# A change to a kernel

A Trainium2 kernel in Tile. Each change is traced through the code before it is run; then its result is given, and at the end why.

## The inputs

The reference program's inputs, by name, type and shape:

~~~text
x: float32 [4, 512, 256]
ctx_1024: float32 [4, 512, 256]
g_xattn: float32 [2]
g_ffn: float32 [2]
L0_xattn_wq: float32 [256, 256]
L0_xattn_bq: float32 [256]
L0_xattn_wk: float32 [256, 256]
L0_xattn_bk: float32 [256]
L0_xattn_wv: float32 [256, 256]
L0_xattn_bv: float32 [256]
L0_xattn_wo: float32 [256, 256]
L0_xattn_bo: float32 [256]
L0_xattn_pos_bias: float32 [512, 512]
L0_xattn_gamma: float32 [256]
L0_xattn_beta: float32 [256]
L0_xattn_w1: float32 [256, 1024]
L0_xattn_b1: float32 [1024]
L0_xattn_w2: float32 [1024, 256]
L0_xattn_b2: float32 [256]
L0_ffn_w_router: float32 [8, 256]
L0_ffn_w1_stack: float32 [8, 256, 256]
L0_ffn_w2_stack: float32 [8, 256, 256]
L0_ffn_ws1: float32 [512, 256]
L0_ffn_ws2: float32 [256, 512]
L1_xattn_Wq: float32 [256, 256]
L1_xattn_Wk: float32 [256, 256]
L1_xattn_Wv: float32 [256, 256]
L1_xattn_gru_wih: float32 [768, 256]
L1_xattn_gru_whh: float32 [768, 256]
L1_xattn_gru_bih: float32 [768]
L1_xattn_gru_bhh: float32 [768]
L1_xattn_slot_norm_w: float32 [256]
L1_xattn_input_norm_w: float32 [256]
L1_ffn_router_w: float32 [8, 256]
L1_ffn_gate_w: float32 [8, 256, 512]
L1_ffn_gate_b: float32 [8, 512]
L1_ffn_up_w: float32 [8, 256, 512]
L1_ffn_up_b: float32 [8, 512]
L1_ffn_down_w: float32 [8, 512, 256]
L1_ffn_down_b: float32 [8, 256]
~~~

## The kernel

This version passes the check below. Parts that the changes do not touch are left out, as marked.

~~~python
from contextlib import ExitStack
import concourse.bass as bass
import concourse.tile as tile
from concourse import mybir
from concourse.masks import make_identity
from concourse._compat import with_exitstack
FP = mybir.dt.float32
AF = mybir.ActivationFunctionType
ALU = mybir.AluOpType
AX = mybir.AxisListType
P = 128
B, T, D = 4, 512, 256
NT = T // P
ND = D // P
H = 1024
NH = H // P
E = 8
FS = 512
FF = 512
NFF = FF // P
WIN = 64
ITERS = 3
N = B * T
BLK = 256
KB = BLK // P
CAP = N
# ... lines 27 to 33 stand in the diff
FAR = 4 * N
AWAY = 4 * ROWS
I32 = mybir.dt.int32
ROW_VECS = ["bv", "bo", "gamma", "beta", "b2"]
ROW_W = len(ROW_VECS) * D + 4
COL_VECS = {
    "bq": 2, "bk": 2, "b1": NH, "snw": 2, "inw": 2, "bih": 6, "bhh": 6,
    "gate_b": E * NFF, "up_b": E * NFF,
}
COL_AT = {}
_at = 0
for _k, _n in COL_VECS.items():
    COL_AT[_k] = _at
    _at += _n
COL_W = _at
@with_exitstack
def flamingo_kernel(
    ctx: ExitStack, tc: tile.TileContext,
    x, cx, rows, cols, wqkvo, pos_bias, w1, w2,
    router0, w1_stack, w2_stack, ws1, ws2,
    wqkv1, wih, whh,
    router1, gate_w, up_w, down_w, down_b, out,
):
    nc = tc.nc
    PSUM = bass.MemoryType.PSUM
    const = ctx.enter_context(tc.tile_pool(name="const", bufs=1))
    wst = ctx.enter_context(tc.tile_pool(name="wst", bufs=5))
    small = ctx.enter_context(tc.tile_pool(name="small", bufs=4))
    ps_mm = ctx.enter_context(tc.tile_pool(name="ps_mm", bufs=4, space=PSUM))
    ps_tr = ctx.enter_context(tc.tile_pool(name="ps_tr", bufs=2, space=PSUM))
    ps_tok = ctx.enter_context(tc.tile_pool(name="ps_tok", bufs=2, space=PSUM))
    def mm_tile():
        return ps_mm.tile([P, T], FP, tag="mm", name="mm")
    def tr_tile():
        return ps_tr.tile([P, T], FP, tag="tr", name="tr")
    def tok_tile():
        return ps_tok.tile([P, 2, D], FP, tag="tok", name="tok")
    def chunked(w):
        return w.rearrange("(n p) f -> p n f", p=P)
    def load_w(name, *parts):
        n = sum(w.shape[0] // P for w in parts)
        f = parts[0].shape[1]
        t = wst.tile([P, n, f], FP, tag="w", name=name)
        at = 0
        for w in parts:
            k = w.shape[0] // P
            nc.sync.dma_start(out=t[:, at : at + k, :], in_=chunked(w))
            at += k
        return t
    xs, cs = [], []
    for b in range(B):
        xt = const.tile([P, NT, D], FP, tag=f"x{b}", name=f"x{b}")
        ct = const.tile([P, NT, D], FP, tag=f"c{b}", name=f"c{b}")
        xs.append(xt)
        cs.append(ct)
    def load_tokens(b):
        nc.sync.dma_start(out=xs[b], in_=chunked(x[b]))
        nc.sync.dma_start(out=cs[b], in_=chunked(cx[b]))
    half = NT // 2
    for g in range(2):
        part = slice(g * half, (g + 1) * half)
        nc.sync.dma_start(out=xs[0][:, part, :], in_=chunked(x[0])[:, part, :])
    nc.sync.dma_start(out=cs[0], in_=chunked(cx[0]))
    wqkvo_t = wst.tile([P, 4 * ND, D], FP, tag="w", name="wqkvo_t")
    for g in range(2):
        part = slice(g * 2 * ND, (g + 1) * 2 * ND)
        nc.sync.dma_start(out=wqkvo_t[:, part, :], in_=chunked(wqkvo)[:, part, :])
    col_t = const.tile([P, COL_W], FP, tag="cols", name="col_t")
    nc.scalar.dma_start(out=col_t, in_=cols)
    gcol = const.tile([P, 2, ND], FP, tag="gcol", name="gcol")
    row_t = const.tile([P, ROW_W], FP, tag="rows", name="row_t")
    ident = const.tile([P, P], FP, tag="ident", name="ident")
    make_identity(nc, ident)
    ones = const.tile([P, P], FP, tag="ones", name="ones")
    nc.gpsimd.memset(ones, 1.0)
# ... lines 109 to 123 left out
    def row_b(name, n=NT):
        return row(name).unsqueeze(1).to_broadcast([P, n, D])
# ... lines 126 to 149 left out
    full = iota("full", [[0, E], [BLK, E]], [P, E, E])
    slot = iota("slot", [[1, NBLK], [0, E]], [P, NBLK, E])
# ... lines 152 to 157 left out
    dram = ctx.enter_context(tc.tile_pool(name="dram", bufs=1, space=bass.MemoryType.DRAM))
    zero = const.tile([P, W1], FP, tag="zero", name="zero")
    nc.gpsimd.memset(zero, 0.0)
    sorted_x = dram.tile([ROWS, D], FP, tag="sorted_x", name="sorted_x")
    sorted_x1 = dram.tile([ROWS, W1], FP, tag="sorted_x1", name="sorted_x1")
    sorted_y = dram.tile([NBLK * BLK, D], FP, tag="sorted_y", name="sorted_y")
# ... lines 164 to 171 left out
    def clear(rows, width):
        for at, n in [(h, 1024) for h in range(0, E * CAP, 1024)] + [(E * CAP, BLK)]:
            nc.sync.dma_start(
                out=rows[at : at + n, :].rearrange("(p k) d -> p k d", p=P),
                in_=zero[:, :width].unsqueeze(1).to_broadcast([P, n // P, width]),
# ... lines 177 to 220 left out
    class Experts:
        def __init__(self, name, rows, rw, norm_eps, gate):
            self.name, self.rw, self.norm_eps, self.gate = name, rw, norm_eps, gate
            self.xs, self.ys = rows, sorted_y
# ... lines 225 to 236 left out
        def choose(self, lp):
# ... lines 238 to 243 left out
            def bc(a):
                return a.unsqueeze(2).to_broadcast(shape)
            def pick(hot, src, mx, tag):
                cand = s8(tag + "c")
                nc.vector.tensor_tensor(cand, src, bc(mx), ALU.is_equal)
                nc.vector.tensor_tensor(
                    cand, cand, rev.unsqueeze(1).to_broadcast(shape), ALU.mult
# ... lines 251 to 267 left out
            both = small.tile([P, NT + 1, E], FP, tag="both", name="both", bufs=2)
# ... lines 269 to 290 left out
            self.w.append(w)
            self.hots.append(hots)
            self.picked.append(both)
        def count(self):
# ... lines 295 to 297 left out
            for i in range(1, NT + 1):
                nc.tensor.matmul(
                    pp[:, i * E :], ones, flat[:, : (NT + 1 - i) * E],
# ... lines 301 to 303 left out
        def locate(self, pp):
            b = len(self.row)
            rows_at = small.tile([P, NT + 1, E], FP, tag="rows_at", name="rows_at", bufs=2)
            nc.vector.tensor_tensor(
                rows_at, pp.rearrange("p (a b) -> p a b", b=E),
                self.base.unsqueeze(1).to_broadcast([P, NT + 1, E]), ALU.add,
# ... lines 310 to 320 left out
            at = small.tile([P, 2 * NT], I32, tag="at", name="at", bufs=2)
            nc.vector.tensor_copy(at, row)
            self.row.append(row)
            return at
        def scatter(self, xn, at, tiles, last=False):
            for i in tiles:
                for k in range(2):
# ... lines 328 to 333 left out
                    tc.declare_no_dep(
                        ins.ins, group=self.name, reason="rows of other tokens"
                    )
                    tc.add_to_no_dep_group(self.name, ins.ins)
                    if last:
                        tc.declare_no_dep(ins.ins, group="early", reason="rows of full blocks")
# ... lines 340 to 347 left out
        def compare(self, n, op, name):
            more = small.tile([P, E, E], FP, tag="s88", name="more")
            nc.vector.tensor_tensor(more, n.unsqueeze(2).to_broadcast([P, E, E]), full, op)
            return self.sum8(more, name)
        def begun(self):
            return self.compare(self.rows_taken(), ALU.is_gt, "count")
        def upto(self, count):
            before = small.tile([P, E, E], FP, tag="s88", name="before")
            nc.vector.tensor_tensor(
                before, count.unsqueeze(1).to_broadcast([P, E, E]), upto, ALU.mult
            )
            return self.sum8(before, "ends")
        def plan(self, name, slots, ends, step, first=None):
            past = small.tile([P, NBLK, E], FP, tag="past", name="past", bufs=1)
            past = past[:, :slots, :]
            nc.vector.tensor_tensor(
                past, slot[:, :slots, :], ends.unsqueeze(1).to_broadcast([P, slots, E]), ALU.is_ge
# ... lines 365 to 367 left out
            nc.vector.tensor_tensor(
                past, past, step.unsqueeze(1).to_broadcast([P, slots, E]), ALU.mult
            )
            start = small.tile([P, NBLK], FP, tag="start", name="start", bufs=1)
# ... lines 372 to 374 left out
            if first is not None:
                nc.vector.tensor_scalar(start, start, first, None, ALU.add)
            nc.vector.tensor_scalar(start, start, float(BLK), None, ALU.mult)
            nc.vector.scalar_tensor_tensor(start, who, float(CAP), start, ALU.mult, ALU.add)
            tab = const.tile([P, 3, slots], I32, tag=f"tab{name}", name=f"tab{name}")
            nc.vector.tensor_copy(tab[:, 2, :], who)
            nc.vector.tensor_scalar(tab[:, 0, :], who, float(E - 1), None, ALU.min)
            nc.vector.tensor_scalar(tab[:, 1, :], start, float(ROWS - BLK), None, ALU.min)
            return tab, who
        def blocks(self):
            count = self.begun()
            ends = self.upto(count)
            self.tab, _ = self.plan(self.name, NBLK, ends, count)
            self.shift = shift = const.tile([P, E], FP, tag="shift", name="shift")
            nc.vector.tensor_tensor(shift, ends, count, ALU.subtract)
            nc.vector.scalar_tensor_tensor(
                shift, shift, float(BLK), region, ALU.mult, ALU.subtract
            )
        def place(self, b):
            shape = [P, 2 * NT, E]
            by = small.tile(shape, FP, tag="by", name="by", bufs=2)
            nc.vector.tensor_tensor(
                by, self.hots[b].rearrange("p k a b -> p (k a) b"),
                self.shift.unsqueeze(1).to_broadcast(shape), ALU.mult,
            )
            off = small.tile([P, 2 * NT], FP, tag="off", name="off", bufs=2)
            nc.vector.tensor_reduce(off, by, AX.X, ALU.add)
            back = const.tile([P, 2 * NT], I32, tag=f"back{b}", name=f"back{b}")
            nc.vector.tensor_tensor(back, off, self.row[b], ALU.add)
            self.back.append(back)
        def early(self):
            n = self.rows_taken()
            nc.vector.tensor_scalar(n, n, float(BLK), None, ALU.subtract)
            fulls = self.compare(n, ALU.is_ge, "count")
            ends = self.upto(fulls)
            taken = const.tile([P, E], FP, tag="taken", name="taken")
            nc.vector.tensor_tensor(taken, fulls, ends, ALU.subtract)
            nc.vector.tensor_scalar(taken, taken, float(EARLY), 0.0, ALU.add, ALU.max)
            nc.vector.tensor_tensor(taken, taken, fulls, ALU.min)
            self.taken = taken
            self.done = const.tile([P, E], FP, tag="done", name="done")
            nc.vector.scalar_tensor_tensor(
                self.done, taken, float(BLK), region, ALU.mult, ALU.add
            )
            return self.plan("early", EARLY, self.upto(taken), taken)
        def late(self):
            count = self.begun()
            left = small.tile([P, E], FP, tag="left", name="left")
            nc.vector.tensor_tensor(left, count, self.taken, ALU.subtract)
            step = small.tile([P, E], FP, tag="step", name="step")
            nc.vector.tensor_copy(step, count)
            nc.vector.tensor_tensor(
                step[:, : E - 1], step[:, : E - 1], self.taken[:, 1:], ALU.subtract
            )
            return self.plan(
                "late", NBLK - EARLY, self.upto(left), step, first=self.taken[:, 0:1]
            )
        def label_rows(self, xr, b):
            row = self.row[b]
            nc.vector.tensor_copy(xr[:, :, AT_2 + 1], row[:, :NT])
            nc.vector.tensor_tensor(
                xr[:, :, AT_DIFF + 1], row[:, NT:], row[:, :NT], ALU.subtract
            )
        def label(self, xr, b):
            hots, w = self.hots[b], self.w[b]
            nc.vector.tensor_copy(xr[:, :, AT_2], w[:, 1, :])
            nc.vector.tensor_tensor(xr[:, :, AT_DIFF], w[:, 0, :], w[:, 1, :], ALU.subtract)
            nc.vector.tensor_scalar(xr[:, :, AT_TOKEN], token, float(b * T), None, ALU.add)
            which = small.tile([P, 2, NT, E], FP, tag="which", name="which", bufs=2)
            for k in range(2):
                nc.vector.tensor_tensor(
                    which[:, k], hots[:, k], number.unsqueeze(1).to_broadcast([P, NT, E]),
                    ALU.mult,
                )
            nc.vector.tensor_reduce(xr[:, :, AT_2 + 2], which[:, 0], AX.X, ALU.add)
            second = small.tile([P, NT], FP, tag="second", name="second", bufs=2)
            nc.vector.tensor_reduce(second, which[:, 1], AX.X, ALU.add)
            nc.vector.tensor_tensor(
                xr[:, :, AT_DIFF + 2], second, xr[:, :, AT_2 + 2], ALU.subtract
            )
        def block(self, s, tab=None):
            tab = self.tab if tab is None else tab
            sp = [mybir.EngineType.SP]
            why = "a sum of eight zeros and ones, bounded by min"
            e = nc.values_load(
                tab[0:1, 0, s : s + 1], engines=sp, min_val=0, max_val=E - 1,
                skip_runtime_bounds_check_because=why,
            )
            at = nc.values_load(
                tab[0:1, 1, s : s + 1], engines=sp, min_val=0, max_val=ROWS - BLK,
# ... lines 465 to 470 stand in the diff
            return nc.sync.dma_start(out=xb, in_=self.rows(self.xs, at))
        def turn(self, pool, xb, evac=evac):
            tp = tr_tile()
            for c in range(ND):
                for k in range(KB):
                    at_c = c * BLK + k * P
                    nc.tensor.transpose(
                        tp[:, at_c : at_c + P], xb[:, k, c * P : (c + 1) * P], ident
                    )
            xT = pool.tile([P, ND, BLK], FP, tag="xT", name="xT")
            evac(xT.rearrange("p c t -> p (c t)"), tp)
            return xT
        def store(self, pool, s, op, evac=evac):
            yb = pool.tile([P, KB, D], FP, tag="yb", name="yb")
            evac(yb, op)
            nc.sync.dma_start(out=self.rows(self.ys, s * BLK), in_=yb)
        def gather(self, got, b, tiles):
            for n, i in enumerate(tiles):
                for k in range(2):
                    q = k * NT + i
                    nc.gpsimd.indirect_dma_start(
                        out=got[:, 2 * n + k, :], out_offset=None, in_=self.ys[:, :],
                        in_offset=bass.IndirectOffsetOnAxis(
                            ap=self.back[b][:, q : q + 1], axis=0
                        ),
                    )
        def combine(self, got, b, i, n):
            acc = xs[b][:, i, :]
            for k in range(2):
                nc.vector.scalar_tensor_tensor(
                    acc, got[:, 2 * n + k, :], self.w[b][:, k, i : i + 1], acc,
                    ALU.mult, ALU.add,
                )
    moe0 = Experts("moe0", sorted_x, rw0, 0.0, tg[:, 2:3])
    moe1 = Experts("moe1", sorted_x1, rw1, 1e-9, tg[:, 3:4])
    in_order = {
        mybir.EngineType.PE, mybir.EngineType.DVE, mybir.EngineType.Activation,
        mybir.EngineType.SP,
    }
    bp1 = ctx.enter_context(tc.tile_pool(name="b1", bufs=1))
    bp2 = ctx.enter_context(tc.tile_pool(name="b2", bufs=2))
    st_a = ExitStack()
    ap = st_a.enter_context(tc.tile_pool(name="a1", bufs=1))
    ap2 = st_a.enter_context(tc.tile_pool(name="a2", bufs=2))
    st_o = ExitStack()
    st_o.enter_context(tc.manual_schedule(engines=in_order))
    pw = ap.tile([P, NT, T], FP, tag="h1T", name="pw", bufs=2)
    for i in range(NT):
        js = slice(max(i - 1, 0) * P, min(i + 2, NT) * P)
        nc.sync.dma_start(out=pw[:, i, js], in_=chunked(pos_bias)[:, i, js])
    nc.sync.dma_start(out=row_t, in_=rows.partition_broadcast(P))
    load_tokens(1)
    for k, v in enumerate(("gamma", "beta")):
        i = ROW_VECS.index(v) * D
        nc.sync.dma_start(out=gcol[:, k, :], in_=rows[i : i + D].rearrange("(c p) -> p c", p=P))
    w1_t = load_w("w1_t", w1)
    w2_t = load_w("w2_t", w2)
    load_tokens(2)
    ws = wst.tile([P, 2 * ND, FS], FP, tag="w", name="ws")
    ws_t = ws[:, :ND, :]
    ws2_t = ws[:, ND:, :].rearrange("p n (m d) -> p (n m) d", d=D)
    nc.sync.dma_start(out=ws_t, in_=chunked(ws1))
    nc.sync.dma_start(out=ws2_t, in_=chunked(ws2))
    nc.sync.dma_start(out=rw0, in_=chunked(router0))
    load_tokens(3)
# ... lines 536 to 541 stand in the diff
    EDGE = 2 * P
    def wq(c, o):
        return feat(wqkvo_t, c, o)
    def wk(c, o):
        return feat(wqkvo_t, ND + c, o)
    def wv(c):
        return wqkvo_t[:, 2 * ND + c, :]
    def wo(c):
        return wqkvo_t[:, 3 * ND + c, :]
    class Norm:
        def __init__(self, tag):
            self.st = small.tile([P, NT, 6], FP, tag=f"st{tag}", name="st", bufs=2)
            self.mv = small.tile([P, NT, 2], FP, tag=f"mv{tag}", name="mv", bufs=2)
            self.ve = small.tile([P, NT], FP, tag=f"ve{tag}", name="ve", bufs=2)
            self.rs = small.tile([P, NT], FP, tag=f"rs{tag}", name="rs", bufs=2)
        def stats(self, src, tiles=TILES):
            for i in tiles:
                nc.vector.bn_stats(self.st[:, i, :], src[:, i, :])
                nc.vector.bn_aggr(self.mv[:, i, :], self.st[:, i, :])
        def power(self, part=slice(0, NT)):
            nc.vector.tensor_scalar(
                self.ve[:, part], self.mv[:, part, 1], 1.0, 1e-5, ALU.mult, ALU.add
            )
            pool.tensor_tensor(self.rs[:, part], self.ve[:, part], mhalf[:, part], ALU.pow)
        def apply(self, dst, src, tiles=TILES):
            for i in tiles:
                nc.vector.tensor_scalar(
                    dst[:, i, :], src[:, i, :], self.mv[:, i, 0:1], self.rs[:, i : i + 1],
                    ALU.subtract, ALU.mult,
                )
    ew = [ap.tile([P, 3, EDGE + 2], FP, tag=f"ew{h}", name=f"ew{h}") for h in range(2)]
    base = ap.tile([P, T], FP, tag="base", name="base")
    nm = small.tile([P, NT], FP, tag="nm", name="nm")
    far = small.tile([P, NT], FP, tag="far", name="far")
    def near(i):
        return slice(max(i - 1, 0) * P, min(i + 2, NT) * P)
    def window_max():
        for i in TILES:
            js = near(i)
            at = js.start - (i - 1) * P
            pool.tensor_tensor(
                pw[:, i, js], pw[:, i, js], inside[:, at : at + js.stop - js.start], ALU.mult
            )
            nc.vector.tensor_reduce(nm[:, i : i + 1], pw[:, i, js], AX.X, ALU.max, negate=True)
    def window_exp():
        for i in TILES:
            nc.scalar.activation(
                pw[:, i, near(i)], pw[:, i, near(i)], AF.Exp, bias=nm[:, i : i + 1]
            )
        nc.scalar.activation(far, nm, AF.Exp)
    def window_turn():
        def turned(*pairs):
            tp = tr_tile()
            for k, (i, j) in enumerate(pairs):
                nc.tensor.transpose(
                    tp[:, k * P : (k + 1) * P], pw[:, i, j * P : (j + 1) * P], ident
                )
            return tp
        def both(tp):
            return tp.rearrange("p (j t) -> p j t", j=2)
        act(ew[0][:, 0:2, :EDGE], both(turned((0, 0), (1, 0), (0, 1), (1, 1))))
        dve(ew[1][:, 1:3, :EDGE], both(turned((2, 2), (3, 2), (2, 3), (3, 3))))
        tp = turned((1, 2), (2, 1))
        act(ew[0][:, 2, P:EDGE], tp[:, :P])
        act(ew[1][:, 0, :P], tp[:, P : 2 * P])
        tp = tr_tile()
        for i in TILES:
            nc.tensor.transpose(
                tp[:, i * P : (i + 1) * P], far[:, i : i + 1].to_broadcast([P, P]), ident
            )
        dve(base, tp)
    mixed = [const.tile([P, D], FP, tag=f"mix{k}", name="mixed") for k in range(3)]
    def mix_rows():
        nc.scalar.activation(tg, row_t[:, ROW_W - 4 :], AF.Tanh)
        pool.tensor_tensor(mixed[2], row("beta"), row("b2"), ALU.add)
        for k, v in enumerate(("gamma", "beta")):
            pool.tensor_scalar(mixed[k], row(v), tg[:, 0:1], None, ALU.mult)
    def spread(v):
        return v.unsqueeze(1).to_broadcast([P, NT, D])
    def in_stats(b, tiles=TILES):
# ... lines 622 to 627 left out
    def in_apply(b, tiles=TILES, eng=pool):
# ... lines 629 to 718 left out
    def attend(b, behind=()):
# ... lines 720 to 740 left out
        for fn, of in behind:
            fn(*of)
# ... lines 743 to 774 left out
    def ff_in(b, **between):
        a = A[b]
        a["h1T"] = []
        for fc in range(NH):
            if fc % 4 == 0:
                a["h1T"].append(ap.tile([P, NH // 2, T], FP, tag="h1T", name="h1T", bufs=2))
# ... lines 781 to 783 left out
            for fn, of in between.get(f"f{fc}", ()):
                fn(*of)
# ... lines 786 to 803 left out
    def out_apply(b, tiles=TILES):
# ... lines 805 to 824 left out
    def moe_turn(b):
# ... lines 826 to 828 left out
        a["lp"] = moe0.logits(a["xnT"])
    def moe_choose(b):
        moe0.choose(A[b]["lp"])
    def moe_count(b):
        A[b]["pp"] = moe0.count()
    def moe_locate(b):
        a = A[b]
        moe0.scatter(a["xn"], moe0.locate(a["pp"]), TILES)
# ... lines 837 to 840 left out
    def shared_in(b, **between):
        a = A[b]
        hs = a["hs"] = bp1.tile([P, FS // P, T], FP, tag="hs", name="hs")
        for f in range(FS // P):
# ... lines 845 to 847 left out
            for fn, of in between.get(f"f{f}", ()):
                fn(*of)
# ... lines 850 to 963 left out
    def product_turn():
        both = []
        for at in (0, ND):
# ... lines 967 to 975 left out
            both.append(w)
# ... lines 977 to 987 left out
            tp = tr_tile()
            for i in TILES:
                nc.tensor.transpose(
                    tp[:, i * P : (i + 1) * P], cs[b][:, i, c * P : (c + 1) * P], ident
                )
            if c == 0:
                nc.vector.tensor_scalar(pT[:, c, :], tp, col("inw", c), None, ALU.mult)
            else:
                nc.scalar.activation(pT[:, c, :], tp, AF.Copy, scale=col("inw", c))
        return pT
    def ctx_keys(b, pT):
        kT = kpool.tile([P, ND, T], FP, tag=f"kT{b}", name=f"kT{b}")
        for o in range(ND):
            kp = mm_tile()
            project(kp, [(feat(wkq, c, o), pT[:, c, :]) for c in range(ND)])
            if o == 0:
                nc.vector.tensor_scalar(kT[:, o, :], kp, col("snw", o), None, ALU.mult)
            else:
                nc.scalar.activation(kT[:, o, :], kp, AF.Copy, scale=col("snw", o))
        kTs.append(kT)
    def ctx_values(b, pT):
        for g in range(NT // 2):
            vp = tok_tile()
            for k in range(2):
                project(
                    vp[:, k, :],
                    [
                        (tokens(pT, c, 2 * g + k), wqkv1_t[:, 2 * ND + c, :])
                        for c in range(ND)
                    ],
                )
            (act, dve)[g](cs[b][:, 2 * g : 2 * g + 2, :], vp)
    moe_turn(3)
    moe_choose(3)
    shared_in(3)
    moe_count(3)
    moe_locate(3)
    nat = product_turn()
    shared_out(3, 0)
    moe0.blocks()
    shared_out(3, 1)
    wkq = product(*nat)
    p0 = ctx_turn(0)
    ctx_keys(0, p0)
    ctx_values(0, p0)
    class Block:
        def __init__(self, s):
            self.s = s
            e, self.at = moe0.block(s)
            self.w = wst.tile([P, 2 * ND, D], FP, tag="w", name="w0")
            for h, src in enumerate((w1_stack, w2_stack)):
                nc.sync.dma_start(
                    out=self.w[:, h * ND : (h + 1) * ND, :],
                    in_=chunked(src[bass.ds(e * D, D), :]),
                )
        def rows(self):
            self.xb = ep2.tile([P, KB, D], FP, tag="xb", name="xb")
            moe0.fetch(self.xb, self.at)
        def turn(self):
            self.xT = moe0.turn(ep2, self.xb, act)
        def up(self):
            he = self.he = ep2.tile([P, ND, BLK], FP, tag="he", name="he")
            hp = mm_tile().rearrange("p (f t) -> p f t", f=ND)
            for f in range(ND):
                project(
                    hp[:, f, :],
                    [(feat(self.w, c, f), self.xT[:, c, :]) for c in range(ND)],
                )
            relu2(bp2, he.rearrange("p f t -> p (f t)"), hp.rearrange("p f t -> p (f t)"))
        def down(self):
            op = tok_tile()
            for k in range(KB):
                project(
                    op[:, k, :],
                    [(tokens(self.he, f, k), self.w[:, ND + f, :]) for f in range(ND)],
# ... lines 1063 to 1081 stand in the diff
            ctx_norm(s // 4)
# ... lines 1083 to 1088 stand in the diff
        ctx_values(b, pT)
    st_b.close()
    wih_t = load_w("wih_t", wih)
    whh_t = load_w("whh_t", whh)
    clear(sorted_x1, W1)
    with ExitStack() as st_c:
        cp = st_c.enter_context(tc.tile_pool(name="c1", bufs=1))
        cp2 = st_c.enter_context(tc.tile_pool(name="c2", bufs=2))
        scale = float(D) ** -0.5
        hTs = []
        G = {}
        def c0g(b):
            if b:
                moe0.place(b)
            if b == 0:
                got = [bp1.tile([P, 2 * NT, D], FP, tag="hs", name="got")]
            else:
                pool, tag = (bp2, "xn") if b == 1 else (cp2, "xr")
                got = [pool.tile([P, NT, D], FP, tag=tag, name="got") for _ in range(2)]
            n = NT // len(got)
            for h, t in enumerate(got):
                moe0.gather(t, b, range(h * n, (h + 1) * n))
            G[b] = [(got[i // n], i % n) for i in range(NT)], Norm("0")
        def c0x(b, i):
            (got, n), norm = G[b][0][i], G[b][1]
            moe0.combine(got, b, i, n)
            norm.stats(xs[b], [i])
            if i == NT - 1:
                norm.power()
        def c0s(b):
            s0 = bp1.tile([P, NT, D], FP, tag="xnT", name="s0")
            G[b][1].apply(s0, xs[b])
            hT = cp.tile([P, ND, T], FP, tag=f"hT{b}", name=f"hT{b}")
            transpose_tokens(hT, s0)
            hTs.append(hT)
        C, S = {}, {}
        def c1a(b):
            c1a1(b)
            c1a2(b)
        def c1a1(b):
            hT = hTs[b]
            sq = const.tile([P, ND, T], FP, tag="rows", name="sq")
            nc.scalar.activation(sq, hT, AF.Square)
            nc.gpsimd.tensor_tensor(sq[:, 0, :], sq[:, 0, :], sq[:, 1, :], ALU.add)
            S[b] = sq
        def c1a2(b):
            sq = S[b]
            sp = tok_tile().rearrange("p a b -> p (a b)")[:, :NT]
            for i in range(NT):
                project(sp[:, i : i + 1], [(tokens(sq, 0, i), ones[:, 0:1])])
            rs = small.tile([P, NT], FP, tag="rs", name="rs")
            rsqrt4(rs, sp, 1.0 / D, 1e-6)
            S[b] = rs
        def c1b(b):
            hT, rs = hTs[b], S[b]
            bp = tr_tile()
            for i in range(NT):
                nc.tensor.transpose(
                    bp[:, i * P : (i + 1) * P], rs[:, i : i + 1].to_broadcast([P, P]), ident
                )
            sn = cp2.tile([P, ND, T], FP, tag="sn", name="sn")
            for c in range(ND):
                nc.vector.tensor_tensor(sn[:, c, :], hT[:, c, :], bp, ALU.mult)
            S[b] = sn
        def c1s(b):
            kT, v, sn = kTs[b], cs[b], S.pop(b)
            ex = cp2.tile([P, NT, T], FP, tag="ex", name="ex")
            vs = cp2.tile([P, NT, D + 1], FP, tag="vs", name="vs")
            def divide(j, se):
                nc.vector.reciprocal(vs[:, j, D : D + 1], se)
                nc.vector.tensor_scalar(
                    vs[:, j, 0:D], v[:, j, :], vs[:, j, D : D + 1], None, ALU.mult
                )
            sums = []
            for j in range(NT):
                scp = mm_tile()
                project(scp, [(tokens(kT, c, j), sn[:, c, :]) for c in range(ND)])
                nb = small.tile([P, 1], FP, tag="nb", name="nb")
                nc.vector.tensor_reduce(nb, scp, AX.X, ALU.max)
                nc.vector.tensor_scalar(nb, nb, -scale, None, ALU.mult)
                se = small.tile([P, 1], FP, tag="se", name="se")
# ... lines 1170 to 1172 left out
                sums.append(se)
# ... lines 1174 to 1179 left out
        def c1u1(b, behind=None):
            ex, vs = C[b]
            u = bp1.tile([P, NT, D], FP, tag="xnT", name="u")
            for i in range(NT):
                up = tok_tile().rearrange("p a b -> p (a b)")[:, : D + 1]
                project(up, [(tokens(ex, j, i), vs[:, j, :]) for j in range(NT)])
                rd = small.tile([P, 1], FP, tag="rd", name="rd")
                nc.vector.tensor_scalar(rd, up[:, D : D + 1], 1e-6, None, ALU.add)
                nc.vector.reciprocal(rd, rd)
                nc.scalar.activation(u[:, i, :], up[:, 0:D], AF.Copy, scale=rd)
# ... lines 1190 to 1196 left out
        def c2(b, mix=nc.gpsimd, **between):
            hT, uT = hTs[b], C.pop(b)
            xg = [(wih_t, c, uT[:, c, :]) for c in range(ND)]
            hg = [(whh_t, c, hT[:, c, :]) for c in range(ND)]
            rz = bp1.tile([P, 4, T], FP, tag="hs", name="rz")
            for g in range(4):
# ... lines 1203 to 1205 left out
                for fn, of in between.get(f"g{g}", ()):
                    fn(of)
# ... lines 1208 to 1213 left out
            for o in range(ND):
# ... lines 1215 to 1224 left out
                news.append(n)
                if o:
                    update(o - 1)
            for fn, of in between.get("end", ()):
                fn(of)
# ... lines 1230 to 1269 left out
        def d0b2(b):
            xr, xnT = R[b]
            R[b] = xr, moe1.logits(xnT)
        def d0b3(b):
            xr, lp = R[b]
            moe1.choose(lp)
            moe1.label(xr, b)
        def d0c1(b):
            R[b] = R[b][0], moe1.count()
        def d0c2(b):
            xr, pp = R[b]
            R[b] = xr, moe1.locate(pp)
            moe1.label_rows(xr, b)
        def d0c3(b, tiles=range(NT)):
            moe1.scatter(*R[b], tiles, b >= EARLY_B)
        class Job:
            def __init__(self, turn, s, plan, early):
                self.turn, self.s, self.early = turn, s, early
                self.tab, whos = plan
                self.who = whos[:, s : s + 1]
            def loads(self, rows_last=False):
                turn = self.turn
                e, self.at = moe1.block(self.s, self.tab)
                pool, tag = [(const, "x0"), (const, "x1"), (const, "x2"), (const, "rows")][turn % 4]
                self.xb = pool.tile([P, KB, W1], FP, tag=tag, name="xb")
                self.gu = wst.tile([P, 2 * ND, FF], FP, tag="w", name="gu")
                self.dn = const.tile([P, NFF, D], FP, tag=f"c{turn % 3}", name="dn")
                self.bias = cp2.tile([P, 2, NFF], FP, tag="bias", name="bias", bufs=3)
                self.db = const.tile([P, D], FP, tag=f"mix{turn % 3}", name="db")
                if not rows_last:
                    self.rows()
# ... lines 1301 to 1305 left out
                if rows_last:
                    self.rows()
# ... lines 1308 to 1313 left out
                nc.sync.dma_start(
                    out=self.db, in_=down_b[bass.ds(e, 1), :].to_broadcast([P, D])
                )
            def rows(self):
                ins = moe1.fetch(self.xb, self.at)
                if self.early:
                    tc.add_to_no_dep_group("early", ins.ins)
# ... lines 1321 to 1324 left out
            def turn_rows(self):
                self.xT = moe1.turn(cp2, self.xn, nc.scalar.copy)
            def choice1(self):
# ... lines 1328 to 1331 left out
                nc.vector.tensor_tensor(
                    val, xb[:, :, AT_DIFF : AT_DIFF + 3],
                    mine.unsqueeze(2).to_broadcast([P, KB, 3]), ALU.mult,
# ... lines 1335 to 1338 left out
                nc.vector.tensor_tensor(
                    hot, number.unsqueeze(1).to_broadcast([P, KB, E]),
                    val[:, :, 2:3].to_broadcast([P, KB, E]), ALU.is_equal,
                )
                nc.vector.tensor_tensor(
                    hot, hot, moe1.done.unsqueeze(1).to_broadcast([P, KB, E]), ALU.mult
# ... lines 1345 to 1362 left out
            def up(self, f):
                gu, bias = self.gu, self.bias
                if f == 0:
                    self.h = bp2.tile([P, NFF, BLK], FP, tag="xn", name="h")
                hp = mm_tile().rearrange("p (h t) -> p h t", h=2)
                for g in range(2):
                    project(
                        hp[:, g, :],
                        [(feat(gu, g * ND + c, f), self.xT[:, c, :]) for c in range(ND)],
                    )
                sl = bp2.tile([P, BLK], FP, tag="relu", name="sl")
                nc.scalar.activation(sl, hp[:, 0, :], AF.Silu, bias=bias[:, 0, f : f + 1])
                nc.vector.scalar_tensor_tensor(
                    self.h[:, f, :], hp[:, 1, :], bias[:, 1, f : f + 1], sl, ALU.add, ALU.mult
                )
# ... lines 1378 to 1389 left out
            def down(self, keep=True):
                both = cp2.tile([P, 2, KB, D], FP, tag="ex", name="y")
                self.y, self.z = both[:, 0], both[:, 1]
                for k in range(KB):
                    op = tok_tile()[:, 0, :]
                    project(op, [(tokens(self.h, f, k), self.dn[:, f, :]) for f in range(NFF)])
                    nc.vector.tensor_tensor(self.y[:, k, :], op, self.db, ALU.add)
                    if keep:
                        self.keep(k)
                    else:
                        self.finish(k)
            def keep(self, k):
# ... lines 1402 to 1405 left out
                if k == KB - 1:
                    nc.sync.dma_start(out=moe1.rows(results, self.at), in_=self.z)
            def finish(self, k):
# ... lines 1409 to 1418 left out
                tc.declare_no_dep(ins.ins, group="out", reason="rows of other tokens")
# ... lines 1420 to 1446 left out
        def first_loads(_):
            early = moe1.early()
            jobs.extend(Job(s, s, early, True) for s in range(EARLY))
# ... lines 1450 to 1459 left out
        d0a1(0)
        u = c1u1(2)
        d0a2(0)
        d0a3(0)
        c1u2(2, u)
        c1a1(3)
        c2(
            1, mix=nc.vector, g0=[(c1a2, 3), (d0b1, 0)], g1=[(d0b2, 0), (d0b3, 0)],
            g2=[(c1b, 3)], g3=[(d0c1, 0)],
        )
        d0c2(0)
        d0c3(0)
        c2(
            2, mix=nc.vector, g0=[(d0a1, 1), (d0a2, 1)], g1=[(d0a3, 1)], g2=[(d0b1, 1)],
            g3=[(d0b2, 1), (d0b3, 1)],
        )
        c1s(3)
        d0a1(2)
        u = c1u1(3)
        d0a2(2)
        d0c1(1)
        d0c2(1)
        d0a3(2)
        d0c3(1)
        c1u2(3, u)
        d0b1(2, act)
        d0b2(2)
        d0b3(2)
        c2(
            3, mix=nc.vector, g0=[(d0c1, 2), (d0c2, 2), (d0c3, 2)], g1=[(first_loads, 0)],
            end=[(first_norm, 0)],
        )
        jobs[0].choice1()
        jobs[0].choice2()
        last = B - 1
        late = []
        def plan_late():
            late.append(moe1.late())
            jobs.extend(Job(EARLY + s, s, late[0], False) for s in range(NBLK - EARLY))
        route = {
            (0, 4): [lambda: d0a1(last), lambda: d0a2(last)],
            (1, 1): [lambda: d0a3(last)],
            (1, 4): [lambda: d0b1(last, act)],
            (2, 0): [lambda: d0b2(last)],
            (2, 1): [lambda: d0b3(last)],
            (2, 3): [lambda: d0c1(last), lambda: d0c2(last), lambda: d0c3(last)],
            (3, 1): [plan_late],
        }
        def on_the_way(*at):
            for fn in route.get(at, ()):
                fn()
        def work(s, end, first=0):
            job = jobs[s]
            following = jobs[s + 1] if s + 1 < end else None
            if s + 2 < min(end, len(jobs)) and s + 2 != EARLY:
                jobs[s + 2].loads()
            for f in range(NFF):
                job.up(f)
                if f == 0:
                    if s > first:
                        for k in range(KB):
                            jobs[s - 1].finish(k)
                    job.gather()
                if following and f == 1:
                    following.norm()
                if following and f == 2:
                    following.choice1()
                if following and f == 3:
                    following.choice2()
                on_the_way(s, f)
                if s == EARLY - 2 and f == 3:
                    jobs[EARLY].loads(rows_last=True)
                    following = jobs[s + 1]
            if following:
# ... lines 1534 to 1547 stand in the diff
                jobs[s].loads()
            jobs[SURE].norm()
            jobs[SURE].choice1()
            jobs[SURE].choice2()
            jobs[SURE].turn_rows()
            for s in range(SURE, NBLK):
                work(s, NBLK, SURE)
    st_k.close()
def kernel(**inputs):
    import numpy as np
    import concourse.bacc as bacc
    from concourse.bass_utils import run_bass_kernel_spmd
    a = {k: np.asarray(v) for k, v in inputs.items()}
    x0 = {k[len("L0_xattn_") :]: v for k, v in a.items() if k.startswith("L0_xattn_")}
    x1 = {k[len("L1_xattn_") :]: v for k, v in a.items() if k.startswith("L1_xattn_")}
    def chunks(v):
        return v.reshape(-1, P).T
    col_src = {
        "bq": x0["bq"], "bk": x0["bk"], "b1": x0["b1"],
        "snw": x1["slot_norm_w"], "inw": x1["input_norm_w"],
        "bih": x1["gru_bih"], "bhh": x1["gru_bhh"],
        "gate_b": a["L1_ffn_gate_b"], "up_b": a["L1_ffn_up_b"],
    }
    arrays = {
        "x": a["x"],
        "cx": a["ctx_1024"],
        "rows": np.concatenate([x0[n] for n in ROW_VECS] + [a["g_xattn"], a["g_ffn"]]),
        "cols": np.concatenate([chunks(col_src[n]) for n in COL_VECS], axis=1),
        "wqkvo": np.concatenate([x0[n] for n in ("wq", "wk", "wv", "wo")], axis=0),
        "pos_bias": x0["pos_bias"],
        "w1": x0["w1"],
        "w2": x0["w2"],
        "router0": a["L0_ffn_w_router"].T,
        "w1_stack": a["L0_ffn_w1_stack"].transpose(0, 2, 1).reshape(E * D, D),
        "w2_stack": a["L0_ffn_w2_stack"].transpose(0, 2, 1).reshape(E * D, D),
        "ws1": a["L0_ffn_ws1"].T,
        "ws2": a["L0_ffn_ws2"].T,
        "wqkv1": np.concatenate([x1[n].T for n in ("Wq", "Wk", "Wv")], axis=0),
        "wih": x1["gru_wih"].T,
        "whh": x1["gru_whh"].T,
        "router1": a["L1_ffn_router_w"].T,
        "gate_w": a["L1_ffn_gate_w"],
        "up_w": a["L1_ffn_up_w"],
        "down_w": a["L1_ffn_down_w"],
        "down_b": a["L1_ffn_down_b"],
    }
    arrays = {f"in_{k}": np.ascontiguousarray(v) for k, v in arrays.items()}
    nc = bacc.Bacc("TRN2", target_bir_lowering=False, num_devices=1)
    args = [
        nc.dram_tensor(k, v.shape, mybir.dt.from_np(v.dtype), kind="ExternalInput").ap()
        for k, v in arrays.items()
    ]
    args.append(nc.dram_tensor("out", (B, T, D), FP, kind="ExternalOutput").ap())
    with tile.TileContext(nc) as tc:
        flamingo_kernel(tc, *args)
    r = run_bass_kernel_spmd(nc, [arrays], core_ids=[0])
    return r.results[0]["out"]
~~~

## The check

Each version is built for the chip and then run in the instruction-level simulator with its race detector on. The run must end, and the outputs must be finite and agree with the reference within bounds. A version can fail by a data race, a semaphore race, a deadlock, NaN or inf, wrong values, a read of memory that it has not written, or a refusal by the build. The simulator fills memory that was never written with NaN and refuses most reads of bytes that still belong to an earlier tile. Tile gives a tile its slot at its first write; tiles of one tag take their slots in the order in which the code first writes them, while other ready work may be reordered; a deadlock over slots is found when the kernel is built.

## Change 1, to the kernel above

~~~diff
--- before.py
+++ after.py
@@ -27,7 +27,7 @@
 NBLK = (2 * N - E) // BLK + E
 ROWS = E * CAP + BLK
 EARLY_B = B - 1
-SURE = NBLK - 2
+SURE0, SURE = NBLK - 4, NBLK - 2
 EARLY = -(-(2 * EARLY_B * T - E * (BLK - 1)) // BLK)
 AT_2, AT_DIFF, AT_TOKEN, AT_NORM = D, D + 3, D + 6, D + 7
 W1 = D + 9
@@ -465,6 +465,11 @@
                 skip_runtime_bounds_check_because="a region's start, bounded by min",
             )
             return e, at
+        def used(self, tab, s):
+            return nc.values_load(
+                tab[0:1, 2, s : s + 1], min_val=0, max_val=E,
+                skip_runtime_bounds_check_because="a sum of eight zeros and ones",
+            )
         def rows(self, t, at):
             return t[bass.ds(at, BLK), :].rearrange("(p k) d -> p k d", k=KB)
         def fetch(self, xb, at):
@@ -536,6 +541,11 @@
     nc.sync.dma_start(out=wqkv1_t, in_=chunked(wqkv1))
     nc.sync.dma_start(out=rw1, in_=chunked(router1))
     clear(sorted_x, D)
+    n = (NBLK - SURE0) * BLK
+    nc.sync.dma_start(
+        out=sorted_y[SURE0 * BLK :, :].rearrange("(p k) d -> p k d", p=P),
+        in_=zero[:, :D].unsqueeze(1).to_broadcast([P, n // P, D]),
+    )
     act, dve, pool = nc.scalar.copy, nc.vector.tensor_copy, nc.gpsimd
     A = [{} for _ in range(B)]
     TILES = range(NT)
@@ -1063,19 +1073,27 @@
                 )
             moe0.store(ep2, self.s, op, dve)
     AHEAD = 3
-    blocks = [Block(s) for s in range(AHEAD)]
+    blocks = []
+    def load_block(s):
+        blocks.append(Block(s))
+        blocks[-1].rows()
+    def block(s, first, end):
+        if s + 1 < end:
+            blocks[s + 1].turn()
+        blocks[s].up()
+        if s > first:
+            blocks[s - 1].down()
+    for s in range(AHEAD):
+        blocks.append(Block(s))
     for s in range(AHEAD):
         blocks[s].rows()
     blocks[0].turn()
-    for s in range(NBLK):
-        if s + AHEAD < NBLK:
-            blocks.append(Block(s + AHEAD))
-            blocks[-1].rows()
-        if s + 1 < NBLK:
-            blocks[s + 1].turn()
-        blocks[s].up()
-        if s:
-            blocks[s - 1].down()
+    for s in range(SURE0):
+        if s == SURE0 - 3:
+            more0 = moe0.used(moe0.tab, SURE0)
+        if s + AHEAD < SURE0:
+            load_block(s + AHEAD)
+        block(s, 0, SURE0)
         if s == 2:
             moe0.place(0)
         if s in (4, 8, 12):
@@ -1083,6 +1101,15 @@
         if s in (6, 10, 14):
             ctx_scale((s - 2) // 4)
     blocks[-1].down()
+    with tc.If(more0 < E, preferred_fallthrough_block=False):
+        for s in range(SURE0, SURE0 + AHEAD):
+            load_block(s)
+        blocks[SURE0].turn()
+        for s in range(SURE0, NBLK):
+            block(s, SURE0, NBLK)
+            if s + AHEAD < NBLK:
+                load_block(s + AHEAD)
+        blocks[-1].down()
     for b in range(1, B):
         pT = ctx_turn(b)
         ctx_keys(b, pT)
@@ -1534,14 +1561,13 @@
                 following.turn_rows()
             job.down(keep=following is not None)
             on_the_way(s, NFF)
+        more = []
         jobs[0].turn_rows()
         for s in range(SURE):
+            if s == SURE - 2:
+                more.append(moe1.used(late[0][0], SURE - EARLY))
             work(s, SURE)
-        more = nc.values_load(
-            late[0][0][0:1, 2, SURE - EARLY : SURE - EARLY + 1], min_val=0, max_val=E,
-            skip_runtime_bounds_check_because="a sum of eight zeros and ones",
-        )
-        with tc.If(more < E):
+        with tc.If(more[0] < E, preferred_fallthrough_block=False):
             for k in range(KB):
                 jobs[SURE - 1].keep(k)
             for s in (SURE, SURE + 1):
~~~

### Trace

1. The hunks, in order.
- Constants: `SURE0 = NBLK - 4` is added.
- `used`: a `values_load` of `tab[0:1, 2, s]`, with no `engines=` argument.
- After `clear(sorted_x, D)`: a sync DMA writes zeros into `sorted_y[SURE0 * BLK :, :]`.
- The moe0 loop is split into `range(SURE0)` and a `tc.If` over the rest; it touches tags `w` (wst, 5 slots), `xb`, `xT`, `he`, `yb` (ep2), PSUM tags `tr`, `mm`, `tok`, and `sorted_y`. Inside the If, `load_block` follows `block`.
- `work` loop: the `more` load moves ahead of `work(SURE - 2)`; the If gains `preferred_fallthrough_block=False`.

2. Numbers. N = 2048, NBLK = (4096 − 8)//256 + 8 = 23, SURE0 = 19, SURE = 21, ROWS = 16640. EARLY = ceil((3072 − 2040)/256) = ceil(1032/256) = 5. `sorted_y` has 5888 rows.

3. The zero fill. n = 4·256 = 1024. The slice is rows 4864..5887, 1024 rows, viewed [128, 8, 256]; the source broadcast is [128, 8, 256]. The name `n` at kernel level could leak into closures. The printed functions bind their own `n` (`load_w`, `row_b`, `c0g`, `c0x`, `early`, `update` region by `news.append(n)`), and the comprehension in `c0g` sees the local `n = NT // len(got)`. `zero` is written by `nc.gpsimd.memset(zero, 0.0)` earlier, and W1 = 265 ≥ 256. Each destination element is named once, as the Trainium skill's page "DMA: Bandwidth & Descriptors" requires; it allows a repeating source.

4. Does the fill race with the stores of slots 19..22? That page warns that a shared queue is not a substitute for waiting on the first DMA's completion, so the order of these writes has to come from a dependency. Both DMAs name the pool tile `sorted_y`, and the `declare_no_dep` calls printed are attached to scatters and to `finish`, not to `store`, `gather` or the fill. The write-after-write edge fill → `store` and the read edge → `gather` are therefore tracked.

5. Main loop by hand. Prologue: blocks 0, 1, 2 and `blocks[0].turn()`. s = 0: load 3, turn 1, up 0. s = 1: load 4, turn 2, up 1, down 0. s = 15: load 18 (18 < 19). s = 16: `more0` loaded, no load since 19 < 19 is false; turn 17, up 16, down 15. s = 18: no turn, up 18, down 17. The list holds 19 entries, so `blocks[-1].down()` is block 18. Every block 0..18 is stored once. The hooks at s = 2, 4, 8, 12, 6, 10, 14 all lie under 19.

6. `more0` reads `tab[0, 2, 19]`, written by `tensor_copy(tab[:, 2, :], who)` in `moe0.blocks()`, before the loop; index 19 < 23. `who` counts experts with slot ≥ `ends[e]`, so it equals 8 exactly when the block total is ≤ 19. Then slots 19..22 hold no token and skipping is right. The old `more` load also had no `engines=`, so the new function keeps that call form.

7. Skipped path: what does `gather` read? `back = off + row`, with shift = (ends − count)·256 − region, gives rows below total·256 ≤ 4864, all stored. The operand is `self.ys[:, :]`, the whole tile, and rows 4864.. are defined by the fill. No NaN is left in the viewed range. With 4096 assignments over 8 experts the total lies between 16 and 23, so either path may run.

8. Taken path by hand. Loads append blocks 19, 20, 21 at indices 19, 20, 21. turn 19. s = 19: turn 20, up 19, no down; load 22 (22 < 23). s = 20: turn 21, up 20, down 19. s = 21: turn 22, up 21, down 20. s = 22: up 22, down 21. `blocks[-1].down()` is 22. Unused slots get `e = min(who, 7)` and start min(…, ROWS − BLK), the spare block zeroed by `clear`.

9. Slots of tag `w` in the If. `wqkv1_t` stays live, since `ctx_values` reads it after the If. When load 22 is written, blocks 19, 20, 21 are still waiting on `down`: 4 block tiles plus `wqkv1_t` make 5. In the passing loop, at s ≥ 1 the load of s + 3 is written while s − 1..s + 2 are unreleased, which asks for 5 block tiles plus `wqkv1_t`, so that load waits for `down(s − 1)`. The If asks for fewer. The pool of `wkq` is in lines left out; if it also held a `w` slot, load 22 would wait on `down(19)`, whose work needs nothing behind that load on the sync queue except its own store.

10. That exception needs following. In order on the sync queue: weights 22, rows 22, then store 19. The slot of `w` for block 19 is freed by the matmuls of `down(19)`, not by the store. Those need `he` 19 and a `tok` bank, both available. Rows 22 need an `xb` slot, freed by turn 19 or turn 20, already issued. `yb` 19 needs a slot freed by an earlier store, issued before the If. No cycle forms. The depth of ep2 is left out; three `xb` loads ahead of the first turn are the prologue's demand, and inside the If the fourth comes after two turns.

11. Do tiles cross the If boundary? All of blocks 0..18 finish before it. Inside, `xb`, `xT`, `he`, `yb`, relu scratch and PSUM tiles are written and last read within the body. Only `ident`, `moe0.tab`, `sorted_x` and `sorted_y` come from outside, read or partly overwritten. Each `mm` and `tok` group is opened by `project` as before. Tiles live across in shared pools, such as `wqkv1_t` and the context tiles of `ctx_norm` and `ctx_scale`, keep their slots. Whether `st_o` (`manual_schedule`) is still open at the new If is in lines left out. The printed `close` calls are only `st_b` and `st_k`.

12. The moved `more` load. `late[0]` is appended by `plan_late` at route (3, 1), during `work(3)`; the load is at s = 19. It reads `tab[0, 2, 16]` of a table with NBLK − EARLY = 18 slots, tag `tablate`, which nothing rewrites. The value equals the one read before. The register lives across `work(19)` and `work(20)`; `work(19)` tests 21 < min(21, 23), false, so no `loads` and no further `values_load` fall in between. `more0` likewise has no block load between s = 16 and the If. Register demand stays small.

13. `preferred_fallthrough_block=False` is a keyword whose acceptance cannot be seen in the printed code, and the Trainium skill does not say. By its name it chooses code layout, not meaning.

14. Weighing. No fault was traced to a failure: indices, list positions and slot demands close in steps 5 to 10. The open points are builder behaviour: the new keyword and an If in the middle of the kernel, which would show as a refusal or slot deadlock at build. The riskiest new access is `gather` reading `self.ys[:, :]` when the If is skipped; the line `out=sorted_y[SURE0 * BLK :, :]` of the zero fill closes it. The forecast is a pass.

Verdict before the run: it passes the check (chance of passing: 80 in 100).

### Result

The version passed the check. It also gave the right result on a Trainium2 chip.

## Why change 1 passed

A near version deadlocked:

~~~text
DeadlockException: Deadlock detected!
Tile both_5745 (needed by I-5746, InstMemset from kernel.py::269) is waiting for a slot of tag 'both' (without tag= or offset=, a tile's tag is its name) of pool 'small' (bufs=2); all of that tag's slots are held by both_5262, both_5480.
Tile w0_2924 (needed by I-2917, BassTileConditionalBlock from kernel.py::1106) is waiting for a slot of tag 'w' of pool 'wst' (bufs=5); only 2 of that tag's slots are held (by whh_t_2915, wih_t_2913), but this control-flow block can't start until as many are free as its body uses.
If the tiles on a line above must be live at the same time, raise bufs= for their tag or give some of them another tag.
[cut]
~~~

From that version to this one:

~~~diff
--- before.py
+++ after.py
@@ -1102,14 +1102,12 @@
             ctx_scale((s - 2) // 4)
     blocks[-1].down()
-    wih_t = load_w("wih_t", wih)
-    whh_t = load_w("whh_t", whh)
     with tc.If(more0 < E, preferred_fallthrough_block=False):
-        for s in range(SURE0, SURE0 + 2):
+        for s in range(SURE0, SURE0 + AHEAD):
             load_block(s)
         blocks[SURE0].turn()
         for s in range(SURE0, NBLK):
             block(s, SURE0, NBLK)
-            if s + 2 < NBLK:
-                load_block(s + 2)
+            if s + AHEAD < NBLK:
+                load_block(s + AHEAD)
         blocks[-1].down()
     for b in range(1, B):
@@ -1118,4 +1116,6 @@
         ctx_values(b, pT)
     st_b.close()
+    wih_t = load_w("wih_t", wih)
+    whh_t = load_w("whh_t", whh)
     clear(sorted_x1, W1)
     with ExitStack() as st_c:
~~~

The tight place is the slot count of tag `w` at the new `tc.If(more0 < E, ...)`. The rule comes from the message, not from a skill page: a control-flow block "can't start until as many are free as its body uses". The body makes four `w0` tiles, blocks 19 to 22, and `wst` has `bufs=5`, so at most one other `w` tile may stay held across the If.

In the near version `wih_t = load_w("wih_t", wih)` and `whh_t = load_w("whh_t", whh)` stand before the If. Their printed readers are in `c2`, after it. Five slots less `whh_t_2915` and `wih_t_2913` leave three, so `w0_2924` waits for ever. Loading only two blocks ahead inside the body did not avoid this. The wait of `both_5745` likely follows from the stalled block.

In this version both loads stay after `st_b.close()`. `wqkv1_t` and `wkq` are also read after the If, in `ctx_values` and `ctx_keys`, and their allocations are not printed. The message lists only `whh_t_2915` and `wih_t_2913` as holders, so neither of them held a `w` slot at the stalled block. With the two loads moved behind the If, neither listed holder stands before it, and the body's four tiles fit in the five slots.

On the skipped path, the zero fill of `sorted_y[SURE0 * BLK :, :]` defines rows 4864 to 5887, which `gather` names through `self.ys[:, :]`. Which path the runs took is not shown, and no run without the fill is shown.

The trace in hindsight. Step 9 counted the right tag: "4 block tiles plus `wqkv1_t` make 5" is within `bufs=5`, and its four block tiles are right. Its fallback rested on a guess about the builder: "if it also held a `w` slot, load 22 would wait on `down(19)`". By the message's rule the block does not start until its body's slots are free; 5 − 2 = 3 likely deadlocks, as in the near version. Step 10 followed that case without the entry rule. Step 9 also took the tag of `wqkv1_t` from left-out lines. The message's list of holders does not name that tile, so counting it as a `w` slot is not borne out, and neither is the wait for `down(s − 1)` that step 9 derived from it for the passing loop; steps 10 and 11 named the ep2 depth and `st_o` as left out. The pass settles step 13's keyword, the If in mid-kernel, and that `wkq` does not starve the block.

To carry over. When a change puts tile allocations inside a `tc.If`, for each tag of which the body uses at most `bufs` tiles, count the tiles held across the block and check that the remaining slots cover those the body makes, since the block does not start with fewer. A prefetch into the same tag placed before the If takes slots from that count.
